# Layer 3 scheduling: position of the last ScalarE "minus 2" step, of the range vote on TensorE, and of the first one-hot build on VectorE

A Trainium2 kernel in raw Bass, reviewed for correctness before it was run.

## The reference

~~~python
import numpy as np
import jax
import jax.numpy as jnp
def _softmax(x, axis=-1):
    return jax.nn.softmax(x, axis=axis)
def _gelu(x):
    return jax.nn.gelu(x, approximate=True)
def _silu(x):
    return jax.nn.silu(x)
def _sigmoid(x):
    return jax.nn.sigmoid(x)
def _layernorm(x, axis=-1, eps=1e-05):
    m = jnp.mean(x, axis=axis, keepdims=True)
    v = jnp.var(x, axis=axis, keepdims=True)
    return (x - m) / jnp.sqrt(v + eps)
def _scatter_add(tgt, idx, src, axis=0):
    return tgt.at[idx].add(src)
def _segment_sum(src, seg, n):
    return jax.ops.segment_sum(src, seg, n)
kernel_name = 'mk_adj_preln_d4_adj_r2_5a9217'
def setup_inputs(seed: int=0):
    np.random.seed(seed)
    _w = jnp.asarray
    def _rec_inputs():
        import jax
        import jax.numpy as jnp
        _gk = jax.random.key(seed)
        x = 0.0002141 + 1 * jax.random.normal(jax.random.fold_in(_gk, 1), (2048, 128), jnp.float32)
        _a = jax.random.bernoulli(jax.random.fold_in(_gk, 2), 0.000976562, (2048, 2048))
        _af = _a.astype(jnp.float32)
        adj = _af
        return (x, adj)
    x, adj = _rec_inputs()
    def _L0_gnn_setup():
        import jax, jax.numpy as jnp
        import numpy as np
        N = 3072
        IN_F = 128
        OUT_F = 128
        H = 4
        OUT_PER_HEAD = OUT_F // H
        ALPHA = 0.2
        NEG_BIG = -9000000000000000.0
        key = jax.random.key(seed)
        k1, k2, k3, k4 = jax.random.split(key, 4)
        h_mat = jax.random.normal(k1, (N, IN_F), dtype=jnp.float32)
        adj = (jax.random.uniform(k2, (N, N)) < 0.05).astype(jnp.float32)
        weight = jax.random.normal(k3, (IN_F, H * OUT_PER_HEAD), dtype=jnp.float32) * (1.0 / np.sqrt(IN_F))
        att_weight = jax.random.normal(k4, (H, 2 * OUT_PER_HEAD), dtype=jnp.float32) * (1.0 / np.sqrt(OUT_PER_HEAD))
        return {'h_mat': h_mat, 'adj': adj, 'weight': weight, 'att_weight': att_weight}
    _L0_gnn_all = _L0_gnn_setup()
    _L0_gnn_in = {k: v for k, v in _L0_gnn_all.items() if k in ('weight', 'att_weight')}
    del _L0_gnn_all
    def _L1_gnn_setup():
        import jax, jax.numpy as jnp
        import numpy as np
        N, E, D = (4096, 4096, 128)
        key = jax.random.key(seed)
        k1, k2 = jax.random.split(key)
        X = jax.random.normal(k1, (N, D), dtype=jnp.float32)
        H = jax.random.uniform(k2, (N, E), dtype=jnp.float32)
        return {'X': X, 'H': H}
    _L1_gnn_all = _L1_gnn_setup()
    _L1_gnn_in = {k: v for k, v in _L1_gnn_all.items() if k in ()}
    del _L1_gnn_all
    def _L2_gnn_setup():
        import jax, jax.numpy as jnp
        import numpy as np
        N, C_IN, C_OUT, K = (4096, 128, 128, 3)
        key = jax.random.key(seed)
        k1, k2, k3 = jax.random.split(key, 3)
        x = jax.random.normal(k1, (N, C_IN), dtype=jnp.float32)
        L = jax.random.normal(k2, (N, N), dtype=jnp.float32) / np.sqrt(N).astype(np.float32)
        W = jax.random.normal(k3, (K, C_OUT, C_IN), dtype=jnp.float32) / np.sqrt(C_IN).astype(np.float32)
        return {'x': x, 'L': L, 'W': W}
    _L2_gnn_all = _L2_gnn_setup()
    _L2_gnn_in = {k: v for k, v in _L2_gnn_all.items() if k in ('W',)}
    del _L2_gnn_all
    def _L3_gnn_setup():
        import jax, jax.numpy as jnp
        import numpy as np
        N_NODE = 2048
        N_FEA_IN = 128
        N_FEA_OUT = 128
        key = jax.random.key(seed)
        k_x, k_a, k_w, k_att = jax.random.split(key, 4)
        stdv_w = 1.0 / np.sqrt(N_FEA_OUT)
        stdv_a = 1.0 / np.sqrt(2 * N_FEA_OUT)
        X = jax.random.normal(k_x, (N_NODE, N_FEA_IN), dtype=jnp.float32)
        A = jax.random.uniform(k_a, (N_NODE, N_NODE), dtype=jnp.float32)
        W = jax.random.uniform(k_w, (N_FEA_IN, N_FEA_OUT), minval=-stdv_w, maxval=stdv_w, dtype=jnp.float32)
        a = jax.random.uniform(k_att, (1, 2 * N_FEA_OUT), minval=-stdv_a, maxval=stdv_a, dtype=jnp.float32)
        return {'X': X, 'A': A, 'W': W, 'a': a}
    _L3_gnn_all = _L3_gnn_setup()
    _L3_gnn_in = {k: v for k, v in _L3_gnn_all.items() if k in ('W', 'a')}
    del _L3_gnn_all
    return {'x': x, 'adj': adj, 'L0_gnn_weight': _L0_gnn_in['weight'], 'L0_gnn_att_weight': _L0_gnn_in['att_weight'], 'L2_gnn_W': _L2_gnn_in['W'], 'L3_gnn_W': _L3_gnn_in['W'], 'L3_gnn_a': _L3_gnn_in['a']}
def reference(x, adj, L0_gnn_weight, L0_gnn_att_weight, L2_gnn_W, L3_gnn_W, L3_gnn_a):
    import jax
    import jax.numpy as jnp
    def _L0_gnn_ref(h_mat, adj, weight, att_weight):
        import jax, jax.numpy as jnp
        import numpy as np
        N = 3072
        IN_F = 128
        OUT_F = 128
        H = 4
        OUT_PER_HEAD = OUT_F // H
        ALPHA = 0.2
        NEG_BIG = -9000000000000000.0
        n = h_mat.shape[0]
        wh = jnp.matmul(h_mat, weight).reshape(n, H, OUT_PER_HEAD)
        a_src = att_weight[:, :OUT_PER_HEAD]
        a_dst = att_weight[:, OUT_PER_HEAD:]
        logit_parent = jnp.einsum('nhf,hf->nh', wh, a_src)
        logit_child = jnp.einsum('nhf,hf->nh', wh, a_dst)
        e = jax.nn.leaky_relu(logit_parent[:, None, :] + logit_child[None, :, :], ALPHA)
        att = jnp.where(adj[..., None] > 0, e, NEG_BIG)
        att = jax.nn.softmax(att, axis=1)
        h_prime = jnp.einsum('njh,jhf->nhf', att, wh)
        return h_prime.reshape(n, -1)
    def _L1_gnn_ref(X, H):
        import jax, jax.numpy as jnp
        import numpy as np
        N, E, D = (4096, 4096, 128)
        msg = jnp.matmul(H.T, X)
        inv_deg = 1.0 / H.sum(axis=0)
        inv_deg = jnp.where(jnp.isinf(inv_deg), 0.0, inv_deg)
        return msg * inv_deg[:, None]
    def _L2_gnn_ref(x, L, W):
        import jax, jax.numpy as jnp
        import numpy as np
        N, C_IN, C_OUT, K = (4096, 128, 128, 3)
        k = W.shape[0]
        T0 = x
        T1 = L @ x
        out = T0 @ W[0].T
        if k > 1:
            out = out + T1 @ W[1].T
        for j in range(2, k):
            T2 = 2.0 * (L @ T1) - T0
            out = out + T2 @ W[j].T
            T0, T1 = (T1, T2)
        return out
    def _L3_gnn_ref(X, A, W, a):
        import jax, jax.numpy as jnp
        import numpy as np
        N_NODE = 2048
        N_FEA_IN = 128
        N_FEA_OUT = 128
        XW = jnp.matmul(X, W)
        f = W.shape[1]
        s_col = jnp.matmul(XW, a[0, :f])
        s_row = jnp.matmul(XW, a[0, f:])
        Z1 = jax.nn.leaky_relu(s_row[:, None] + s_col[None, :], negative_slope=0.01)
        den = jnp.exp(Z1)
        num = jnp.matmul(A, den)
        att = jnp.where(num != 0, den / jnp.where(num != 0, num, 1.0), 0.0)
        H = jnp.matmul(A, jnp.matmul(att, XW))
        return H
    h = jnp.maximum(_layernorm(x, axis=-1), 0.0)
    x = x + _L0_gnn_ref(h, adj, L0_gnn_weight, L0_gnn_att_weight)
    h = jnp.maximum(_layernorm(x, axis=-1), 0.0)
    x = x + _L1_gnn_ref(h, adj)
    h = jnp.maximum(_layernorm(x, axis=-1), 0.0)
    x = x + _L2_gnn_ref(h, adj, L2_gnn_W)
    h = jnp.maximum(_layernorm(x, axis=-1), 0.0)
    x = x + _L3_gnn_ref(h, adj, L3_gnn_W, L3_gnn_a)
    return x
_drawn_inputs = setup_inputs
def setup_inputs(seed=0):
    import zlib
    import numpy as np
    out = dict(_drawn_inputs(seed))
    spreads = {}
    factors = {'L0_gnn_att_weight': 3.122}
    for name, (base, spread) in spreads.items():
        noise = np.random.default_rng([zlib.crc32(name.encode()), seed]).standard_normal(out[name].shape)
        drawn = base * np.exp(spread * noise) if base else spread * noise
        out[name] = jnp.asarray(drawn.astype(out[name].dtype))
    for name, factor in factors.items():
        out[name] = (out[name] * factor).astype(out[name].dtype)
    return out
~~~

## The kernel before

This version passed the check below.

Parts that the change does not touch are left out, as marked.

~~~python
import concourse.bass as bass
from concourse import mybir
from contextlib import ExitStack
F32 = mybir.dt.float32
F32R = mybir.dt.float32r
I32 = mybir.dt.int32
BF16 = mybir.dt.bfloat16
ALU = mybir.AluOpType
ACT = mybir.ActivationFunctionType
AX_X = mybir.AxisListType.X
P = 128
N = 2048
T = N // P
D = 128
H = 4
F = D // H
F1 = F + 1
HALF = N // 2
HT = T // 2
GT = 4
NG = T // GT
BANK = 512
PW = 3 * D + 2
PC = 3 * D + 1
WC = H * F1 + H
CHUNKS = ((0, 5), (5, 10), (10, 16))
NC = len(CHUNKS)
EPS = 1e-5
TINY = 1.2e-38
KB = 1024
LOW = 1.25
def gnn_stack(nc, x, adj, w0, att0, w2, w3, a3, out):
    ctx = ExitStack()
    with ctx:
        def at(name, kb, shape, dt=F32):
            return nc.alloc_sbuf_tensor_at(name, shape, dt, offset=int((kb + LOW) * KB))
        def sem(name):
            return ctx.enter_context(nc.semaphore(name))
        A = at("A", 0, [P, T, N], BF16)
        ATr = at("ATr", 0, [P, T, HALF], F32R)
        AT = at("AT", 64, [P, T, N], BF16)
        X = at("X", 128, [P, T, D])
        WX = at("WX", 136, [P, T, WC])
        WH = WX[:, :, 0:H * F1].rearrange("p t (h f) -> p t h f", f=F1)
        B = 144.5
# ... lines 46 to 63 left out
        O = at("O", B + 57, [P, T, H, F1])
# ... lines 65 to 67 left out
        G = [at(f"G_{b}", B + 4 * b, [P, T, P], BF16) for b in range(2)]
# ... lines 69 to 98 left out
        XW = at("XW", 204, [P, T, D])
# ... lines 100 to 123 left out
        identb = const("identb", [P, P], BF16)
        ones = const("ones", [P, P])
        zeros = const("zeros", [P, P], BF16)
        onesb = const("onesb", [P, P], BF16)
# ... lines 128 to 133 left out
        mk = const("mk", [P, T])
        over3 = const("over3", [P, 1])
        dense3 = const("dense3", [P, 1], I32)
        over = const("over", [P, 1])
# ... lines 138 to 164 left out
        bank = [ctx.enter_context(nc.psum_tensor(f"bank{i}", [P, BANK], F32)) for i in range(8)]
# ... lines 166 to 193 left out
        iota_ready = sem("iota_ready")
        over_ready = sem("over_ready")
        over_bank = sem("over_bank")
        choice = sem("choice")
        g_ready = sem("g_ready")
# ... lines 199 to 271 left out
        CREDIT = {uv_free: 2, p_free: 2, oT_ready: 4, o_turned: 2, o_kept: 2, at_copied: 4, mm_copied: 2,
# ... lines 273 to 286 left out
        def sweep(engine, tile_step):
# ... lines 288 to 292 left out
            for it in range(T - 2, T):
                tile_step(it, it % 2)
        def within(it, ahead):
            return not isinstance(it, int) or 0 <= it + ahead < T
        def rounds(engine, lead, follow):
# ... lines 298 to 342 left out
        def _(pool):
            for free, count in CREDIT.items():
                pool.sem_inc(free, count)
            nc.gpsimd.memset(ones[:, :], 1.0).then_inc(const_ready, 1)
            nc.gpsimd.memset(zeros[:, :], 0.0).then_inc(const_ready, 1)
            nc.gpsimd.memset(power[:, :], -0.5).then_inc(const_ready, 1)
# ... lines 349 to 351 left out
            pool.wait_ge(const_ready, 5)
            nc.gpsimd.affine_select(out=ident[:, :], in_=ones[:, :], compare_op=ALU.is_equal, fill=0.0, base=0,
                                    pattern=[[-1, P]], channel_multiplier=1).then_inc(const_ready, 1)
            pool.wait_ge(const_ready, 6)
# ... lines 356 to 484 left out
            def tile3(it, b):
                if within(it, 1):
                    z3(it + 1, 1 - b)
                att3(it, b, 0)
# ... lines 489 to 496 left out
        def _(act):
# ... lines 498 to 587 left out
            def turned_group(dst, use):
                def run(q):
                    act.wait_ge(hT_banks, 4 * use + q + 1)
                    if q >= 2:
                        act.wait_ge(proj_banks, (4 + GT * (q - 1)) if use == 1 else (4 + T + q - 1))
                    nc.scalar.copy(dst[q % 2][:, :], bank[2 + q % 2][:, :]).then_inc(hT_ready, 1)
                return run
            def projected2(q):
                for t in range(GT * q, GT * q + GT):
                    act.wait_ge(proj_banks, 4 + t + 1)
                    nc.scalar.copy(ys[:, t, :], bank[4 + t % 4][:, 0:3 * D]).then_inc(proj_ready, 1)
            def projected3(q):
                act.wait_ge(proj_banks, 4 + T + q + 1)
                nc.scalar.copy(XW[:, GT * q:GT * q + GT, :].rearrange("p t f -> p (t f)"), bank[4 + q][:, :]).then_inc(proj_ready, 1)
            products(accs, 0, PC, turned_group(hTs, 1), projected2)
            products(accs, 1, 3 * D)
            products(accs, 2, 3 * D, turned_group(hTs3, 2), projected3)
            for k in range(8):
                act.wait_ge(bc_bank, 48 + k + 1)
                nc.scalar.copy((cB3, rB3)[k // 4][:, (k % 4) * BANK:(k % 4 + 1) * BANK], bank[4 + k % 2][:, :]).then_inc(bc_copied, 1)
            act.wait_ge(bc_copied, 56)
            def over_all3():
                def den_step(s, jt, b):
                    act.wait_ge(num_bank, 2 * s + 2)
                    for q in range(2):
                        z = zb[q][:, :, :]
                        act.wait_ge(leaky_ready, 2 * s + q + 1)
                        nc.scalar.activation(z, z, ACT.Exp).then_inc(act_seq, 1)
                        act.wait_ge(act_seq, 2 * s + q + 1)
                        nc.scalar.copy(den_hi[b][:, HT * q:HT * q + HT, :], z).then_inc(den_ready, 1)
                def dT_step(s, jt, b, half):
                    for c in range(2):
                        act.wait_ge(att_ready, 2 * s + c + 1)
                        apart(act)
                        lo = HALF * half + BANK * c
                        nc.scalar.activation(dT[c][:, :], rB3[:, lo:lo + BANK], ACT.Exp, bias=c3[:, bass.ds(jt, 1)])
                        nc.scalar.activation(dv[c][:, :], rB3[:, lo:lo + BANK], ACT.Exp, bias=c3s[:, bass.ds(jt, 1)],
                                             scale=0.01).then_inc(dT_ready, 1)
                    act.wait_ge(att_free, s + 1)
                    nc.scalar.copy(xwc[b][:, :], XW[:, bass.ds(jt, 1), :].rearrange("p o f -> p (o f)")).then_inc(xw_cur, 1)
                steps(act, den_step, dT_step)
                for q in range(4):
                    act.wait_ge(u_bank, q + 1)
                    nc.scalar.copy(uT[:, q * BANK:(q + 1) * BANK], bank[4 + q][:, :]).then_inc(uT_ready, 1)
                for q in range(4):
                    act.wait_ge(u_turned, q + 1)
                    nc.scalar.copy(Un[:, 4 * q:4 * q + 4, :].rearrange("p t f -> p (t f)"), bank[q][:, :]).then_inc(un_ready, 1)
            def exp_er(it, b):
                act.wait_ge(e3_copied, it + 3)
                if within(it, -2):
                    act.wait_ge(denc_ready, 3 * it - 3)
                nc.scalar.activation(er[b][:, :], rc[b][:, :], ACT.Exp, scale=0.01).then_inc(er_ready, 1)
            def exp_u(it, b, c):
                act.wait_ge(e3_copied, it + 3)
                act.wait_ge(num3_bank, 4 * it + 4)
                nc.scalar.activation(denc[b][:, c, :], cB3[:, :], ACT.Exp, bias=rc[b][:, c:c + 1]).then_inc(u3_ready, 1)
            def exp_ln(it, b, c):
                n = 4 * it + c
                act.wait_ge(num3_bank, n + 9)
                act.wait_ge(att3_used, n + 1)
                nc.scalar.activation(yc[b][c][:, :], bank[c][:, :], ACT.Ln).then_inc(ln_ready, 1)
                act.wait_ge(ln_ready, n + 1)
                nc.scalar.activation(yc[b][c][:, :], yc[b][c][:, :], ACT.Exp, scale=-1.0).then_inc(y_ready, 1)
            def less2(it, c):
                act.wait_ge(t_ready, 4 * it + c + 5)
                nc.scalar.activation(tc[c % 2][:, :], tc[c % 2][:, :], ACT.Identity, bias=minus2[:, :]).then_inc(less2_ready, 1)
            def exp_dT(it, b):
                act.wait_ge(z3_leaky, it + 1)
                z = dTc[b][:, :, :].rearrange("p j i -> p (j i)")
                nc.scalar.activation(z, z, ACT.Exp).then_inc(dT3_ready, 1)
            def tile3(it, b):
                if within(it, 1):
                    exp_er(it + 1, 1 - b)
                for c in range(4):
                    if within(it, 1) and c < NC:
                        exp_u(it + 1, 1 - b, c)
                    if c == 0:
                        exp_dT(it, b)
                    exp_ln(it, b, c)
                    if c > 0:
                        less2(it, c - 1)
                less2(it, 3)
            def by_slots3():
                nc.scalar.preload_act_table_set("natural_log_exp_and_others")
                nc.scalar.activation(E01[:, :], cB3[:, :], ACT.Exp, scale=0.01).then_inc(e01_ready, 1)
                exp_er(0, 0)
                for c in range(NC):
                    exp_u(0, 0, c)
                sweep(act, tile3)
            choose(act, 3, by_slots3, over_all3)
            products(accs3, 3, 3 * D)
        @block.tensor
        def _(pe):
            def turn_h(src, layer, use):
                for t in range(T):
                    pe.wait_ge(h_ready, NG * layer + t // GT + 1)
                    last = nc.tensor.transpose(bank[t // 4][:, P * (t % 4):P * (t % 4) + P], src[:, t, :], ident[:, :])
                    if t % 4 == 3:
                        last.then_inc(hT_banks, 1)
            def broadcast(dg, n, b):
                pe.wait_ge(diag_ready, n + 1)
                if not isinstance(n, int) or n >= 2:
                    pe.wait_ge(bc_copied, n - 1)
                nc.tensor.matmul(bank[4 + b][:, :], ones[:, :], dg[b][:, :], start=True, stop=True).then_inc(bc_bank, 1)
            pe.wait_ge(const_ready, 7)
            turn_h(h0, 0, 0)
            pe.wait_ge(w_loaded, 80)
            for k in range(3):
                last = nc.tensor.transpose(bank[6][:, P * k:P * k + P], W2[:, k, :], ident[:, :])
            last.then_inc(w2T_banks, 1)
            pe.wait_ge(w2_ready, 1)
            for t in range(T):
                pe.wait_ge(hT_ready, t // 4 + 1)
                last = nc.tensor.matmul(bank[4 + t // 4][:, P * (t % 4):P * (t % 4) + P], hT0[:, P * t:P * t + P],
                                        W0[:, :], start=True, stop=True)
                if t % 4 == 3:
                    last.then_inc(proj_banks, 1)
            pe.wait_ge(proj_ready, 4)
            for t in range(T):
                last = nc.tensor.matmul(bank[7][:, 0:H * F1], ones[:, :], WH[:, t, :, :].rearrange("p h f -> p (h f)"),
                                        start=t == 0, stop=t == T - 1)
            last.then_inc(wsum_bank, 1)
            pe.wait_ge(ext_ready, 1)
            nc.tensor.matmul(bank[5][0:2 * H, 0:P], ext[:, :], ident[:, :], start=True, stop=True).then_inc(ext_bank, 1)
            pe.wait_ge(ext_ready, 2)
            nc.tensor.matmul(bank[5][:, 0:2 * H], ones[0:2 * H, :], exd[:, :], start=True, stop=True).then_inc(ext_bank, 1)
            pe.wait_ge(hT_ready, 4)
            pe.wait_ge(wsum_ready, 1)
            with pe.Fori(0, HT) as g:
                for b in range(2):
                    it = 2 * g + b
                    pe.wait_ge(a_ready, it + 1)
                    for grp in range(2):
                        pe.wait_ge(at_copied, 2 * it + grp + 1)
                        for k in range(8):
                            jt = 8 * grp + k
                            last = nc.tensor.transpose(
                                bankb[2 * b + grp][:, P * k:P * k + P],
                                A[:, bass.ds(it, 1), P * jt:P * jt + P].rearrange("p o n -> p (o n)"), identb[:, :])
                        last.then_inc(at_bank, 1)
                    pe.wait_ge(some_ready, it + 1)
                    for jt in range(T):
                        last = nc.tensor.matmul(bank[6 + b][:, jt:jt + 1],
                                                A[:, bass.ds(it, 1), P * jt:P * jt + P].rearrange("p o n -> p (o n)"),
                                                onesb[:, 0:1], start=True, stop=True)
                    last.then_inc(edge_bank, 1)
            pe.wait_ge(pieces0_ready, 1)
            pe.wait_ge(guard_ready, 1)
            nc.tensor.matmul(bank[5][:, 0:P], onesb[:, :], tri[:, :], start=True, stop=True).then_inc(rank_bank, 1)
            pe.wait_ge(some_ready, T + 2)
            someF = some[:, :, :].rearrange("p i j -> p (i j)")
            ranks = bank[4][:, 0:T * T].rearrange("p (i j) -> p i j", j=T)
            nc.tensor.matmul(bank[4][:, 0:T * T], tri[:, :], someF, start=True, stop=False)
            for first, end in CHUNKS:
                for jt in range(first, end - 1):
                    nc.tensor.matmul(ranks[:, :, jt + 1:end], onesb[:, :],
                                     some[:, :, jt:jt + 1].to_broadcast([P, T, end - 1 - jt]), start=False, stop=False)
            nc.tensor.matmul(bank[4][:, 0:T * T], zeros[:, :], someF, start=False, stop=True).then_inc(rank_bank, 1)
            pe.wait_ge(over_ready, 1)
            nc.tensor.matmul(bank[5][:, 0:1], ones[:, :], over[:, :], start=True, stop=True).then_inc(over_bank, 1)
            pe.wait_ge(at_copied, 2 * T + 4)
            def over_all():
                for n in range(16):
                    broadcast(diag, n, n % 2)
                with pe.Fori(0, 2) as g:
                    for e in range(2):
                        for half in range(2):
# ... lines 755 to 768 left out
                            for t in range(HT):
                                last = nc.tensor.matmul(bank[6 + half][:, F1 * t:F1 * t + F1], oT[half][:, P * t:P * t + P],
                                                        ident[0:F1, 0:F1], start=True, stop=True)
                            last.then_inc(o_turned, 1)
            def gather(it, b):
# ... lines 774 to 784 left out
            def broadcast_rows(it, b):
                for k, target in enumerate((bank[4 + 2 * (b % 2)], bank[5])):
                    pe.wait_ge(rows_ready, 2 * it + k + 1)
                    if k == 0:
                        pe.wait_ge(zc_ready, it + 1)
                    elif not isinstance(it, int) or it > 0:
                        pe.wait_ge(m_copied, it)
                    nc.tensor.matmul(target[:, :], ones[:, :], rows[b % 2][:, k, :, :].rearrange("p h i -> p (h i)"),
                                     start=True, stop=True).then_inc(rows_bank, 1)
            def prepare(it, b):
                if not isinstance(it, int) or it < T - 1:
                    broadcast_rows(it + 1, (b + 1) % 4)
                    gather(it + 1, (b + 1) % 4)
            def slot_output(it, b):
                pe.wait_ge(pc_ready, it + 5)
                pe.wait_ge(w_copied, it + 3)
                if not isinstance(it, int) or it > 0:
                    pe.wait_ge(oc_copied, it)
                for h in range(H):
                    for c in range(NC):
                        last = nc.tensor.matmul(bank[7][:, F1 * h:F1 * h + F1], zc[b][:, c, h, :],
                                                wc[b][:, c, F1 * h:F1 * h + F1], start=c == 0, stop=c == NC - 1)
                last.then_inc(pc_used, 1)
            def by_slots():
                pe.wait_ge(pieces0_ready, 17)
                broadcast_rows(0, 0)
                gather(0, 0)
                rounds(pe, prepare, slot_output)
                pe.sem_inc(bc_bank, 48)
            choose(pe, 0, by_slots, over_all)
            def product(adjacency, pieces, number, columns, turn=None, project=None):
                pe.wait_ge(pieces_ready, NG * number + NG)
                for q in range(NG):
                    with pe.Fori(0, GT // 2) as g:
                        for b in range(2):
                            pe.wait_ge(mm_copied, T * number + GT * q + 2 * g + b + 1)
                            for kt in range(T):
                                last = nc.tensor.matmul(bank[b][:, 0:columns],
                                                        adjacency[:, kt, bass.ds((GT * q + 2 * g + b) * P, P)],
                                                        pieces[:, kt, 0:columns], start=kt == 0, stop=kt == T - 1)
                            last.then_inc(mm_bank, 1)
                    if turn is not None and q >= 1:
                        turn(q - 1)
                    if turn is not None and q >= 2:
                        project(q - 2)
                if turn is not None:
                    project(NG - 2)
                    turn(NG - 1)
                    project(NG - 1)
            def turn_group(layer, use):
                def run(q):
                    pe.wait_ge(h_ready, NG * layer + q + 1)
                    if q >= 2:
                        pe.wait_ge(hT_ready, 4 * use + q - 1)
                    for k in range(GT):
                        last = nc.tensor.transpose(bank[2 + q % 2][:, P * k:P * k + P], h1[:, GT * q + k, :], ident[:, :])
                    last.then_inc(hT_banks, 1)
                return run
            def project2(q):
                pe.wait_ge(hT_ready, 4 + q + 1)
                for t in range(GT * q, GT * q + GT):
                    if t >= 4:
                        pe.wait_ge(proj_ready, 4 + t - 3)
                    k = t % GT
                    nc.tensor.matmul(bank[4 + t % 4][:, 0:3 * D], hTs[q % 2][:, P * k:P * k + P],
                                     W2[:, :, :].rearrange("p k o -> p (k o)"), start=True, stop=True).then_inc(proj_banks, 1)
            def project3(q):
                pe.wait_ge(hT_ready, 8 + q + 1)
                for k in range(GT):
                    last = nc.tensor.matmul(bank[4 + q][:, P * k:P * k + P], hTs3[q % 2][:, P * k:P * k + P],
                                            W3[:, :], start=True, stop=True)
                last.then_inc(proj_banks, 1)
            product(A, pcs, 0, PC, turn_group(2, 1), project2)
            product(AT, pcs2, 1, 3 * D)
            pe.wait_ge(proj_ready, 4 + T)
            product(AT, pcs, 2, 3 * D, turn_group(3, 2), project3)
            pe.wait_ge(proj_ready, 8 + T)
            for k in range(8):
                broadcast(diag3, 48 + k, k % 2)
            pe.wait_ge(bc_copied, 56)
            pe.wait_ge(over_ready, 2)
            nc.tensor.matmul(bank[7][:, 0:1], ones[:, :], over3[:, :], start=True, stop=True).then_inc(over_bank, 1)
            def over_all3():
                for c in range(4):
                    last = nc.tensor.matmul(bank[4 + c][:, :], zeros[:, :], zeros[:, 0:1].to_broadcast([P, BANK]),
                                            start=True, stop=False)
                def num_step(s, jt, b):
                    pe.wait_ge(lo_ready, 2 * s + 2)
                    pe.wait_ge(num_free, 2 * s + 2)
                    for kt in range(T):
                        if isinstance(s, int) and s % T == 0:
                            pe.wait_ge(atr_ready, s + kt + 1)
                        for part, den in enumerate((den_hi, den_lo)):
                            for c in range(2):
                                last = nc.tensor.matmul(bank[2 * b + c][:, :], den[b][:, kt, :],
                                                        ATr[:, kt, BANK * c:BANK * c + BANK],
                                                        start=kt == 0 and part == 0, stop=kt == T - 1 and part == 1)
                                if kt == T - 1 and part == 1:
                                    last.then_inc(num_bank, 1)
                def u_step(s, jt, b, half):
                    pe.wait_ge(xw_cur, s + 1)
                    for c in range(2):
                        pe.wait_ge(att_ready, 2 * s + c + 3)
                        last = nc.tensor.matmul(bank[4 + 2 * half + c][:, :], xwc[b][:, :], mx[c][:, :], start=False,
                                                stop=False)
                    last.then_inc(att_free, 1)
                steps(pe, num_step, u_step)
                for c in range(4):
                    nc.tensor.matmul(bank[4 + c][:, :], zeros[:, :], zeros[:, 0:1].to_broadcast([P, BANK]),
                                     start=False, stop=True).then_inc(u_bank, 1)
                pe.wait_ge(num_free, 4 * T + 4)
                for t in range(T):
                    pe.wait_ge(uT_ready, t // 4 + 1)
                    last = nc.tensor.transpose(bank[t // 4][:, P * (t % 4):P * (t % 4) + P], uT[:, P * t:P * t + P],
                                               ident[:, :])
                    if t % 4 == 3:
                        last.then_inc(u_turned, 1)
            def gather3(it, b):
                pe.wait_ge(g3_ready, it + 1)
                pe.wait_ge(e3_copied, it + 1)
                for c, (first, end) in enumerate(CHUNKS):
                    for jt in range(first, end):
                        nc.tensor.matmul(bank[4 + b][:, P * c:P * c + P], G3[b][:, jt, :],
                                         AT[:, jt, bass.ds(it * P, P)], start=jt == first, stop=jt == end - 1 and c > 0)
                    if c == 0:
                        nc.tensor.matmul(bank[4 + b][:, 0:P], Eb[:, bass.ds(it, 1), :].rearrange("p o s -> p (o s)"),
                                         identb[:, :], start=False, stop=True)
                    for jt in range(first, end):
                        last = nc.tensor.matmul(bank[4 + b][:, P * NC + 3 * c:P * NC + 3 * c + 3], G3[b][:, jt, :],
                                                rp[:, jt, :], start=jt == first, stop=jt == end - 1)
                last.then_inc(g3_used, 1)
            def num3(it, b, c):
                pe.wait_ge(denc_ready, 3 * it + 3)
                pe.wait_ge(t_ready, 4 * it + c + 1)
                for k in range(4):
                    j0 = P * (4 * c + k)
                    for part in range(NC):
                        last = nc.tensor.matmul(bank[c][:, P * k:P * k + P], denc[b][:, part, j0:j0 + P],
                                                ATc3[b][:, part, :], start=part == 0, stop=part == NC - 1)
                last.then_inc(num3_bank, 1)
            def u3(it, b, c):
                pe.wait_ge(att3_ready, 4 * it + c + 9)
                if c == 0:
                    pe.wait_ge(un3_kept, it + 1)
                for k in range(4):
                    last = nc.tensor.matmul(bank[6 + b][:, 0:D], yc[b][c][:, P * k:P * k + P], XW[:, 4 * c + k, :],
                                            start=c == 0 and k == 0, stop=c == 3 and k == 3)
                last.then_inc(att3_used, 1)
            def tile3(it, b):
                for c in range(4):
                    num3(it, b, c)
                    if within(it, -1):
                        u3(it - 1, 1 - b, c)
                if within(it, 2):
                    gather3(it + 2, b)
            def by_slots3():
                pe.wait_ge(rp_ready, 5)
                gather3(0, 0)
                gather3(1, 1)
# ... lines 944 to 949 left out
        def _(dve):
# ... lines 951 to 1044 left out
            then(nc.vector.tensor_tensor(over[:, :], over[:, :], spread[:, H:H + 1], ALU.max))
            dve.sem_inc(over_ready, 1)
            nc.vector.tensor_copy(slotb[:, :, :], slots[:, :, :]).then_inc(choice, 1)
            dve.wait_ge(over_bank, 1)
            nc.vector.tensor_scalar(dense[:, :], bank[5][:, 0:1], 0.0, None, ALU.is_gt).then_inc(choice, 1)
            def finish(o):
# ... lines 1051 to 1204 left out
            then(nc.vector.tensor_tensor(inv[:, :], inv[:, :], deg[:, :], ALU.max))
            then(nc.vector.tensor_reduce(over3[:, :], inv[:, :], AX_X, ALU.max))
            then(nc.vector.tensor_scalar(over3[:, :], over3[:, :], 100.0, None, ALU.is_gt))
            nc.vector.tensor_tensor(over3[:, :], over3[:, :], over[:, :], ALU.max).then_inc(over_ready, 1)
            dve.wait_ge(over_bank, 2)
            nc.vector.tensor_scalar(dense3[:, :], bank[7][:, 0:1], 0.0, None, ALU.is_gt).then_inc(choice, 1)
            def over_all3():
# ... lines 1212 to 1218 left out
                        nc.vector.scalar_tensor_tensor(zb[q][:, :, :], zb[q][:, :, :], 0.01, zb[q][:, :, :], ALU.mult,
                                                       ALU.max).then_inc(leaky_ready, 1)
                def rec_step(s, jt, b, half):
                    dve.wait_ge(att_free, s + 2)
                    for c in range(2):
                        dve.wait_ge(num_bank, 2 * s + c + 5)
                        nc.vector.tensor_scalar(mx[c][:, :], bank[2 * b + c][:, :], TINY, None, ALU.max).then_inc(rec_seq, 1)
                        dve.wait_ge(dT_ready, 2 * s + c + 1)
                        nc.vector.tensor_tensor(dT[c][:, :], dT[c][:, :], dv[c][:, :], ALU.max).then_inc(dmax, 1)
                        dve.wait_ge(dmax, 2 * s + c + 1)
                        nc.vector.scalar_tensor_tensor(dT[c][:, :], bank[2 * b + c][:, :], 0.0, dT[c][:, :],
                                                       ALU.not_equal, ALU.mult).then_inc(num_free, 1)
                        dve.wait_ge(rec_seq, 2 * s + c + 1)
                        dve.wait_ge(num_free, 2 * s + c + 5)
                        nc.vector.reciprocal(mx[c][:, :], mx[c][:, :]).then_inc(rec_ready, 1)
                def second_half():
                    dve.wait_ge(num_bank, 2 * T + 4)
                    narrow(1, range(T))
                steps(dve, leaky_step, rec_step, second_half)
                dve.wait_ge(un_ready, 4)
            def one_hot3(it, b):
                dve.wait_ge(g3_used, it + 1)
                if not isinstance(it, int):
                    apart(dve)
                nc.vector.tensor_tensor(G3[b][:, :, :], iota[:, :].unsqueeze(1).to_broadcast([P, T, P]),
                                        slotb[:, bass.ds(it, 1), :].rearrange("p o j -> p (o j)").unsqueeze(2)
                                        .to_broadcast([P, T, P]), ALU.is_equal).then_inc(g3_ready, 1)
            def edges3(it, b):
                dve.wait_ge(g3_used, it + 3)
                dve.wait_ge(num3_bank, 4 * it + 4)
                nc.vector.tensor_copy(ATc3[b][:, :, :].rearrange("p c i -> p (c i)"), bank[4 + b][:, 0:NC * P])
                pieces = bank[4 + b][:, NC * P:NC * P + 3 * NC].rearrange("p (c k) -> p c k", k=3)
                r_of = rc[b][:, :].unsqueeze(2)
                if within(it, -2):
                    dve.wait_ge(u3_ready, 3 * it - 3)
                nc.vector.tensor_copy(r_of, pieces[:, :, 2:3]).then_inc(rc_seq, 1)
                dve.wait_ge(rc_seq, 3 * it + 1)
                nc.vector.tensor_tensor(r_of, r_of, pieces[:, :, 1:2], ALU.add).then_inc(rc_seq, 1)
                dve.wait_ge(rc_seq, 3 * it + 2)
                nc.vector.tensor_tensor(r_of, r_of, pieces[:, :, 0:1], ALU.add).then_inc(rc_seq, 1)
                dve.wait_ge(rc_seq, 3 * it + 3)
                dve.sem_inc(e3_copied, 1)
            def den3(it, b, c):
                dve.wait_ge(er_ready, it + 1)
                dve.wait_ge(u3_ready, 3 * it + c + 1)
                nc.vector.scalar_tensor_tensor(denc[b][:, c, :], E01[:, :], er[b][:, c:c + 1], denc[b][:, c, :],
                                               ALU.mult, ALU.max).then_inc(denc_ready, 1)
            def times_y(it, b, c):
                n = 4 * it + c
                dve.wait_ge(y_ready, n + 1)
                dve.wait_ge(att3_ready, n + 7)
                nc.vector.tensor_tensor(tc[c % 2][:, :], bank[c][:, :], yc[b][c][:, :], ALU.mult).then_inc(t_ready, 1)
            def leaky3(it, b):
                dve.wait_ge(z3_ready, it + 1)
                z = dTc[b][:, :, :].rearrange("p j i -> p (j i)")
                nc.vector.scalar_tensor_tensor(z, z, 0.01, z, ALU.mult, ALU.max).then_inc(z3_leaky, 1)
            def keep3(it, b):
                dve.wait_ge(att3_used, 4 * it + 12)
                if not isinstance(it, int):
                    apart(dve)
                nc.vector.tensor_tensor(Un[:, bass.ds(it, 1), :].rearrange("p o f -> p (o f)"), bank[6 + b][:, 0:D],
                                        mk[:, bass.ds(it, 1)].to_broadcast([P, D]), ALU.mult).then_inc(un3_kept, 1)
            def tile3(it, b):
                if within(it, 2):
                    one_hot3(it + 2, b)
                for c in range(4):
                    if within(it, 1):
                        if c < NC:
                            den3(it + 1, 1 - b, c)
                        else:
                            leaky3(it + 1, 1 - b)
                    times_y(it, b, c)
                    if c == 2 and within(it, 2):
                        edges3(it + 2, b)
                if within(it, -1):
                    keep3(it - 1, 1 - b)
            def by_slots3():
                nc.vector.tensor_copy(rp[:, :, 0:1], r3[:, :].unsqueeze(2)).then_inc(rp_ready, 1)
                nc.vector.memset(Eb[:, :, :], 0.0).then_inc(rp_ready, 1)
                dve.wait_ge(rp_ready, 2)
                nc.vector.tensor_tensor(r3[:, :].unsqueeze(2), r3[:, :].unsqueeze(2), rp[:, :, 0:1],
                                        ALU.subtract).then_inc(rp_ready, 1)
                dve.wait_ge(rp_ready, 3)
                nc.vector.tensor_copy(rp[:, :, 1:2], r3[:, :].unsqueeze(2)).then_inc(rp_ready, 1)
                nc.vector.tensor_scalar(Eb[:, :, P - 1:P], mk[:, :].unsqueeze(2), 1.0, None, ALU.add)
                dve.wait_ge(rp_ready, 4)
                nc.vector.tensor_tensor(rp[:, :, 2:3], r3[:, :].unsqueeze(2), rp[:, :, 1:2],
                                        ALU.subtract).then_inc(rp_ready, 1)
                one_hot3(0, 0)
                one_hot3(1, 1)
                edges3(0, 0)
                dve.wait_ge(e01_ready, 1)
                for c in range(NC):
                    den3(0, 0, c)
                edges3(1, 1)
                leaky3(0, 0)
                sweep(dve, tile3)
                keep3(T - 1, 1)
                dve.wait_ge(un3_kept, T + 2)
            choose(dve, 3, by_slots3, over_all3)
            for q in range(NG):
                split(Un[:, group(q), :], pcs3, q, rest3)
            for q in range(NG):
                dve.wait_ge(mm_copied, 3 * T + GT * q + GT + 2)
                join(accs3, 3, q, s3)
                nc.vector.tensor_tensor(X[:, group(q), :], X[:, group(q), :], s3[:, :, :], ALU.add).then_inc(x_final, 1)
                dve.wait_ge(x_final, q + 1)
_INS = ["x", "adj", "L0_gnn_weight", "L0_gnn_att_weight", "L2_gnn_W", "L3_gnn_W", "L3_gnn_a"]
def kernel(**inputs):
    import numpy as np
    import concourse.bacc as bacc
    from concourse import mybir as mb
    from concourse.bass_utils import run_bass_kernel_spmd
    nc = bacc.Bacc("TRN2", target_bir_lowering=False, num_devices=1, dynamic_dma_scratch_size=1024)
    arrays, args = {}, []
    for name in _INS:
        a = np.ascontiguousarray(inputs[name])
        arrays[f"in_{name}"] = a
        args.append(nc.dram_tensor(f"in_{name}", a.shape, mb.dt.from_np(a.dtype), kind="ExternalInput").ap())
    args.append(nc.dram_tensor("out_0", (N, D), mb.dt.float32, kind="ExternalOutput").ap())
    gnn_stack(nc, *args)
    r = run_bass_kernel_spmd(nc, [arrays], core_ids=[0])
    return r.results[0]["out_0"]
~~~

## The change

The change tightens the schedule around layer 3's choice between the slot path and the dense path. The range vote (`over3` summed over partitions into bank 7) is issued before the eight row and column broadcasts, so the choice can be known while those broadcasts run. On ScalarE the fourth `less2` of a tile moves into the next tile, behind that tile's first exponentials, so the engine does not stall on VectorE's last product. On VectorE the first one-hot matrix is built before the three-way split of `r3`.

~~~diff
--- before.py
+++ after.py
@@ -661,20 +661,22 @@
                 for c in range(4):
                     if within(it, 1) and c < NC:
                         exp_u(it + 1, 1 - b, c)
                     if c == 0:
+                        if within(it, -1):
+                            less2(it - 1, 3)
                         exp_dT(it, b)
                     exp_ln(it, b, c)
                     if c > 0:
                         less2(it, c - 1)
-                less2(it, 3)
             def by_slots3():
                 nc.scalar.preload_act_table_set("natural_log_exp_and_others")
                 nc.scalar.activation(E01[:, :], cB3[:, :], ACT.Exp, scale=0.01).then_inc(e01_ready, 1)
                 exp_er(0, 0)
                 for c in range(NC):
                     exp_u(0, 0, c)
                 sweep(act, tile3)
+                less2(T - 1, 3)
             choose(act, 3, by_slots3, over_all3)
             products(accs3, 3, 3 * D)
         @block.tensor
         def _(pe):
@@ -858,13 +860,13 @@
             product(AT, pcs2, 1, 3 * D)
             pe.wait_ge(proj_ready, 4 + T)
             product(AT, pcs, 2, 3 * D, turn_group(3, 2), project3)
             pe.wait_ge(proj_ready, 8 + T)
+            pe.wait_ge(over_ready, 2)
+            nc.tensor.matmul(bank[7][:, 0:1], ones[:, :], over3[:, :], start=True, stop=True).then_inc(over_bank, 1)
             for k in range(8):
                 broadcast(diag3, 48 + k, k % 2)
             pe.wait_ge(bc_copied, 56)
-            pe.wait_ge(over_ready, 2)
-            nc.tensor.matmul(bank[7][:, 0:1], ones[:, :], over3[:, :], start=True, stop=True).then_inc(over_bank, 1)
             def over_all3():
                 for c in range(4):
                     last = nc.tensor.matmul(bank[4 + c][:, :], zeros[:, :], zeros[:, 0:1].to_broadcast([P, BANK]),
                                             start=True, stop=False)
@@ -1292,8 +1294,9 @@
                         edges3(it + 2, b)
                 if within(it, -1):
                     keep3(it - 1, 1 - b)
             def by_slots3():
+                one_hot3(0, 0)
                 nc.vector.tensor_copy(rp[:, :, 0:1], r3[:, :].unsqueeze(2)).then_inc(rp_ready, 1)
                 nc.vector.memset(Eb[:, :, :], 0.0).then_inc(rp_ready, 1)
                 dve.wait_ge(rp_ready, 2)
                 nc.vector.tensor_tensor(r3[:, :].unsqueeze(2), r3[:, :].unsqueeze(2), rp[:, :, 0:1],
@@ -1303,9 +1306,8 @@
                 nc.vector.tensor_scalar(Eb[:, :, P - 1:P], mk[:, :].unsqueeze(2), 1.0, None, ALU.add)
                 dve.wait_ge(rp_ready, 4)
                 nc.vector.tensor_tensor(rp[:, :, 2:3], r3[:, :].unsqueeze(2), rp[:, :, 1:2],
                                         ALU.subtract).then_inc(rp_ready, 1)
-                one_hot3(0, 0)
                 one_hot3(1, 1)
                 edges3(0, 0)
                 dve.wait_ge(e01_ready, 1)
                 for c in range(NC):
~~~

## The check

The check is the build for the chip, then a run in the instruction-level simulator with its race detector on. The run must end, and the outputs must be finite and agree with the reference within bounds. The ways it can end:

A. it passes
B. a data race: two accesses to the same memory (SBUF, PSUM or DRAM) that nothing orders, a PSUM bank conflict among them
C. a semaphore race: a wait that different increments can meet, or an increment or clear that is not ordered with a wait and can change what the wait sees
D. deadlock or hang: instructions wait on each other for ever, whether the build finds the cycle, the simulator stops, or the run times out
E. NaN or inf turns up in an output or on the way
F. wrong values: finite, but they differ from the reference by more than the check allows
G. a read of memory that was never written or still holds another tile's data, or an access out of bounds
H. the build refuses the kernel: no space, an operand or instruction that the hardware rules do not allow, or a check of the builder such as low-precision accumulation
I. the chip stops the program with an error

## The review, before the run

**Least trusted: the vote moved ahead of the broadcasts.** In the old order TensorE ran eight `broadcast(diag3, 48 + k, k % 2)`, then `pe.wait_ge(bc_copied, 56)`, then the `over3` matmul. `over_bank` = 2 therefore also meant that every diagonal had been built and consumed, and that `cB3` and `rB3` were complete. In the new order `over_bank` = 2 says nothing about the broadcasts.

VectorE leans on that value. It runs `dve.wait_ge(over_bank, 2)`, writes `dense3`, raises `choice` to 3 and enters `by_slots3`. There `one_hot3(0, 0)` waits only for `g3_used` 1, which the starting credit appears to cover. Next come the copy into `rp`, the `Eb` memset, a wait for `rp_ready` 2 (VectorE's own increments), and the in-place `r3 - rp[:, :, 0:1]`.

ScalarE's `(cB3, rB3)[k // 4]` shows that k = 4..7 broadcast the row terms, so diagonals 4..7 are evidently built from `r3`. `k % 2` means only two `diag3` buffers. Building k = 4 must therefore wait for broadcast 2, and k = 7 for broadcast 5. All of these now follow the vote on TensorE.

The builder of `diag3` is in left-out lines; two engines are plausible.

- **GpSimd builds it.** Its reads of `r3` for k = 4..7 have no visible order against VectorE's overwrite of `r3`. No wait on `bc_bank`, `bc_copied` or `diag_ready` lies between `over_bank` 2 and that write. Eight build, fp32 matmul and copy rounds probably outlast one one-hot, one copy and one memset. This is a write-after-read race, and late rows of `rB3` could receive residuals instead of `r3`.
- **VectorE builds it.** The old kernel passed, so the build must precede the visible `over3` lines. Building k = 2 then needs broadcast 0, while TensorE sits at `pe.wait_ge(over_ready, 2)` ahead of broadcast 0. That is a cycle.

The move pays only if `over3` is ready early, which favours GpSimd as builder. GpSimd's `z3(0, ...)` probably reads `rB3`; it would also need its own `bc_copied` wait now.

**Bank 7 itself is safe.** `project3(3)` wrote it, and `pe.wait_ge(proj_ready, 8 + T)` (4 + 16 + 4 = 24) covers ScalarE's copy. The broadcasts touch only banks 4 and 5. The later dense or slot writes come after `choice` 3.

**TensorE and ScalarE are safe on the broadcasts.** Both keep `wait_ge(bc_copied, 56)` before `choose`, so `gather3` does not overwrite banks 4 and 5 early and `E01` reads a finished `cB3`.

**Deferred `less2`: counts.** `less2(it - 1, 3)` waits for `t_ready` 4·it + 4, which is credit 4 plus 4·it products. It is skipped at static `it` = 0, and `less2(T - 1, 3)` follows the sweep, giving 64 calls in the same order.

**Deferred `less2`: deadlock.** The ScalarE work now ahead of it is `exp_er(it + 1)` and `exp_u(it + 1, ., 0)`. They need `edges3(it + 1)`, which VectorE issues in tile it − 1 before `times_y(it - 1, 3)`. That needs `gather3(it + 1)` at the end of TensorE's tile it − 1, hence `u3(it - 2, 3)` and `less2(it - 2, 3)`, which ran one tile earlier. `num3_bank` 4·it + 8 means `num3(it - 1, 3)` is done. No cycle appears.

**Deferred `less2`: buffer reuse.** `tc[1]` is rewritten by `times_y(it, 1)`, which waits for `att3_ready` 4·it + 8, the finish of `att3(it - 1, 3)`.

**Moved one-hot.** It reads `iota` and `slotb` and writes `G3[0]`. `g3_ready` still counts tile 0 before tile 1. TensorE still waits for `rp_ready` 5, and five increments are visible. `G3`'s address is not shown; an overlap with `diag3` would be a further hazard.

**Numerics and shapes.** No operand, dtype or extent changes.

Chances: A 14%, B 49%, C 2%, D 28%, E 1%, F 4%, G 1%, H 1%, I 0%.

Forecast: B

## The result

The version failed with a data race.

~~~text
RaceCondition: Single-core race (core 0)
READ(r3_211) without proper synchronization with prior op WRITE(r3_211) which is DVE instruction #517, but this READ is only synchronized with DVE instructions through #512.
Prior Instruction I-13269 : DVE TensorTensor wait:S[rp_ready]>=2 out=[dt.float32@r3_211_set:[[16, 128], [1, 16]]] in=[dt.float32@r3_211_set:[[16, 128], [1, 16]], dt.bfloat16@rp_174_set:[[48, 128], [3, 16]]] op=AluOpType.subtract  update:S[rp_ready]++1
Current Instruction I-744 :  PL TensorTensor wait:S[bc_bank]>=51 out=[dt.float32@diag3_0_131_set:[[512, 128], [1, 512]]] in=[dt.float32@ident_167_set:[[128, 128], [0, 4], [1, 128]], dt.float32@r3_211_set:[[16, 128], [1, 4], [0, 128]]] op=AluOpType.mult  update:S[diag_ready]++1
~~~

## The repair

A later version passed the same check. Against the failing version:

~~~diff
--- before.py
+++ after.py
@@ -1293,25 +1293,25 @@
                     if c == 2 and within(it, 2):
                         edges3(it + 2, b)
                 if within(it, -1):
                     keep3(it - 1, 1 - b)
             def by_slots3():
                 one_hot3(0, 0)
                 nc.vector.tensor_copy(rp[:, :, 0:1], r3[:, :].unsqueeze(2)).then_inc(rp_ready, 1)
                 nc.vector.memset(Eb[:, :, :], 0.0).then_inc(rp_ready, 1)
                 dve.wait_ge(rp_ready, 2)
-                nc.vector.tensor_tensor(r3[:, :].unsqueeze(2), r3[:, :].unsqueeze(2), rp[:, :, 0:1],
+                nc.vector.tensor_tensor(deg[:, :].unsqueeze(2), r3[:, :].unsqueeze(2), rp[:, :, 0:1],
                                         ALU.subtract).then_inc(rp_ready, 1)
                 dve.wait_ge(rp_ready, 3)
-                nc.vector.tensor_copy(rp[:, :, 1:2], r3[:, :].unsqueeze(2)).then_inc(rp_ready, 1)
+                nc.vector.tensor_copy(rp[:, :, 1:2], deg[:, :].unsqueeze(2)).then_inc(rp_ready, 1)
                 nc.vector.tensor_scalar(Eb[:, :, P - 1:P], mk[:, :].unsqueeze(2), 1.0, None, ALU.add)
                 dve.wait_ge(rp_ready, 4)
-                nc.vector.tensor_tensor(rp[:, :, 2:3], r3[:, :].unsqueeze(2), rp[:, :, 1:2],
+                nc.vector.tensor_tensor(rp[:, :, 2:3], deg[:, :].unsqueeze(2), rp[:, :, 1:2],
                                         ALU.subtract).then_inc(rp_ready, 1)
                 one_hot3(1, 1)
                 edges3(0, 0)
                 dve.wait_ge(e01_ready, 1)
                 for c in range(NC):
                     den3(0, 0, c)
                 edges3(1, 1)
                 leaky3(0, 0)
                 sweep(dve, tile3)
~~~

## Why

**The fault.** The change lets VectorE overwrite `r3` while GpSimd still has to read it for the layer 3 broadcasts. The overwrite is the in-place subtract in `by_slots3`: `nc.vector.tensor_tensor(r3[:, :].unsqueeze(2), r3[:, :].unsqueeze(2), rp[:, :, 0:1],` with `ALU.subtract`. The tool names it as the prior write, recognisable by `wait:S[rp_ready]>=2` and its `r3` and `rp` operands.

**The read.** The current instruction is a GpSimd multiply of `ident` by four columns of `r3` into `diag3_0`, with `wait:S[bc_bank]>=51`. The layer 3 calls are `broadcast(diag3, 48 + k, k % 2)` for k = 0 to 7, and each adds one to `bc_bank`. If the count stands at 48 before them, as the index 48 + k implies, 51 means that k = 0, 1 and 2 are done. Buffer 0 was last used by k = 2, so this builds the diagonal for k = 4. ScalarE's `(cB3, rB3)[k // 4]` makes that the first row diagonal.

**What ordered the two before.** VectorE reaches the subtract after `dve.wait_ge(over_bank, 2)`. In the old order TensorE issued the vote after all eight broadcasts and `pe.wait_ge(bc_copied, 56)`. The last broadcast had waited for `diag_ready` 56, so every GpSimd build of these diagonals, and with it each build's read of `r3`, was finished. The vote's semaphore carried that order to VectorE without saying so.

**What the move did.** The vote now precedes broadcast 0, so `over_bank` 2 promises nothing about the builds. VectorE sets `dense3`, enters `by_slots3`, builds one one-hot, copies into `rp`, clears `Eb` and subtracts. None of its printed waits on that way depends on a diagonal.

The tool's numbers agree. It puts the subtract at DVE #517 and says the read is ordered only through #512. Counting back over the printed VectorE instructions gives the `Eb` memset 516, the `rp` copy 515, `one_hot3(0, 0)` 514, `dense3` 513, and the last `over3` maximum 512. That maximum raises `over_ready` to 2, which TensorE awaits before the vote and the broadcasts, and `bc_bank` passes it on to GpSimd. The count assumes that `choose` adds no numbered instruction.

The diagonals for k = 5, 6 and 7 should lie open in the same way; the run stopped at this report.

**The repair.** The subtract now writes `deg`, and the two lines that used the remainder read `deg`. No printed line of `by_slots3` writes `r3` any more, so late GpSimd reads find the original values. The three pieces in `rp` come from the same arithmetic.

This is a cure, since the conflicting write is gone. It does not restore the old order: the vote stays ahead of the broadcasts. `deg` was last read, in the printed code, by VectorE's own `over3` steps, and the passing run found no other conflict on it.

The deferred `less2` and the moved `one_hot3(0, 0)` are unchanged in the passing version, so neither is the fault. The early one-hot only put one more VectorE instruction before the subtract.

**Not settled.** The printed lines do not show which slot-path instruction, if any, reads `rB3`, so the size of a wrong result is unknown. Putting the vote back behind `bc_copied` 56 should also close the race; this was not run with the other two moves kept.

## On a chip

The order is missing on a chip too: the Trainium skill's page "Trainium Architecture — The Big Picture" says that the engines run in parallel, synchronise only through semaphores, and make unsynchronised access to the same memory a real hazard. If the subtract came first, as in the tool's order, the row diagonals would carry the remainder of `r3` in place of `r3`, and `rB3` would be wrong. Whether that reaches the output of the slot path is not shown, since the instructions that might read `rB3` there are left out.

## The review in hindsight

The forecast was right, and the review named the cause. The step that decided it was asking what the moved semaphore used to prove: "`over_bank` = 2 therefore also meant that every diagonal had been built and consumed". It then walked VectorE from that wait, write by write, and reached the in-place subtract on `r3`, which the diagonals evidently read.

It inferred from `(cB3, rB3)[k // 4]` and `k % 2` that k = 4 must wait for broadcast 2; the tool's `bc_bank` 51 and `diag3_0` agree with that.

The one cycle that the review described, where it gave a deadlock 28%, needed VectorE as the builder of the diagonals. The builder is in left-out lines, and the tool shows it to be GpSimd. The remark that `z3` "would also need its own `bc_copied` wait" stays open: the later version passed with the vote still early, so either such a wait exists or none is needed.

## What to carry to other kernels

When an instruction that raises a semaphore moves earlier, list everything its old place implied, including work of third engines that its waiters relied on without naming. Then follow each waiter from that semaphore through its writes into shared buffers and its reads of other engines' data, and check for each that some remaining wait orders it with every other engine's accesses. An in-place update of a buffer that another engine also reads is the place to look first; writing the result to another buffer that is free removed the conflict here and kept the earlier issue.
